# Building the slot-to-token table in half-tile waves: wide one-hot compares on the Vector engine, token scaling on the Scalar engine, four matmuls per wave

A Trainium2 kernel in raw Bass, reviewed for correctness before it was run.

## The reference

~~~python
import numpy as np
import jax
import jax.numpy as jnp
def _softmax(x, axis=-1):
    return jax.nn.softmax(x, axis=axis)
def _gelu(x):
    return jax.nn.gelu(x, approximate=True)
def _silu(x):
    return jax.nn.silu(x)
def _sigmoid(x):
    return jax.nn.sigmoid(x)
def _layernorm(x, axis=-1, eps=1e-05):
    m = jnp.mean(x, axis=axis, keepdims=True)
    v = jnp.var(x, axis=axis, keepdims=True)
    return (x - m) / jnp.sqrt(v + eps)
def _scatter_add(tgt, idx, src, axis=0):
    return tgt.at[idx].add(src)
def _segment_sum(src, seg, n):
    return jax.ops.segment_sum(src, seg, n)
kernel_name = 'mk_sandwich_d1_jaxref_r4_cadaa4'
def setup_inputs(seed: int=0):
    np.random.seed(seed)
    _w = jnp.asarray
    def _L0_attn_setup():
        import math
        import jax, jax.numpy as jnp
        import numpy as np
        D_MODEL = 512
        NUM_HEADS = 16
        D_HEAD = D_MODEL // NUM_HEADS
        THETA = 10000.0
        def _rope_tables(seq_len, d_head):
            idx = jnp.arange(0, d_head, 2, dtype=jnp.float32)
            inv_freq = THETA ** (-idx / d_head)
            angles = jnp.arange(seq_len, dtype=jnp.float32)[:, None] * inv_freq[None, :]
            return (jnp.cos(angles), jnp.sin(angles))
        def _apply_rope(x, cos, sin):
            B, H, S, d = x.shape
            xp = x.reshape(B, H, S, d // 2, 2)
            xe, xo = (xp[..., 0], xp[..., 1])
            rot = jnp.stack([xe * cos - xo * sin, xe * sin + xo * cos], axis=-1)
            return rot.reshape(B, H, S, d)
        key = jax.random.key(seed)
        k_x, k_q, k_k, k_v, k_o = jax.random.split(key, 5)
        std = math.sqrt(2.0 / (D_MODEL + D_MODEL))
        x = jax.random.normal(k_x, (4, 512, D_MODEL), dtype=jnp.float32)
        Wq = jax.random.normal(k_q, (D_MODEL, D_MODEL), dtype=jnp.float32) * std
        Wk = jax.random.normal(k_k, (D_MODEL, D_MODEL), dtype=jnp.float32) * std
        Wv = jax.random.normal(k_v, (D_MODEL, D_MODEL), dtype=jnp.float32) * std
        Wo = jax.random.normal(k_o, (D_MODEL, D_MODEL), dtype=jnp.float32) * std
        return {'x': x, 'Wq': Wq, 'Wk': Wk, 'Wv': Wv, 'Wo': Wo}
    _L0_attn_in = _L0_attn_setup()
    def _L0_ffn_setup():
        import jax, jax.numpy as jnp
        import numpy as np
        E = 64
        K = 8
        D = 512
        F = 128
        FS = 128
        key = jax.random.key(seed)
        ks = jax.random.split(key, 9)
        s = 0.02
        return {'x': jax.random.normal(ks[0], (2, 256, D), jnp.float32), 'router_w': jax.random.normal(ks[1], (E, D), jnp.float32) * s, 'Wg': jax.random.normal(ks[2], (E, F, D), jnp.float32) * s, 'Wu': jax.random.normal(ks[3], (E, F, D), jnp.float32) * s, 'Wd': jax.random.normal(ks[4], (E, D, F), jnp.float32) * s, 'Wsg': jax.random.normal(ks[5], (FS, D), jnp.float32) * s, 'Wsu': jax.random.normal(ks[6], (FS, D), jnp.float32) * s, 'Wsd': jax.random.normal(ks[7], (D, FS), jnp.float32) * s, 'Wse': jax.random.normal(ks[8], (1, D), jnp.float32) * s}
    _L0_ffn_in = _L0_ffn_setup()
    _d = {'L0_attn_x': _L0_attn_in['x'], 'L0_attn_Wq': _L0_attn_in['Wq'], 'L0_attn_Wk': _L0_attn_in['Wk'], 'L0_attn_Wv': _L0_attn_in['Wv'], 'L0_attn_Wo': _L0_attn_in['Wo'], 'L0_ffn_router_w': _L0_ffn_in['router_w'], 'L0_ffn_Wg': _L0_ffn_in['Wg'], 'L0_ffn_Wu': _L0_ffn_in['Wu'], 'L0_ffn_Wd': _L0_ffn_in['Wd'], 'L0_ffn_Wsg': _L0_ffn_in['Wsg'], 'L0_ffn_Wsu': _L0_ffn_in['Wsu'], 'L0_ffn_Wsd': _L0_ffn_in['Wsd'], 'L0_ffn_Wse': _L0_ffn_in['Wse']}
    _x0 = _d['L0_attn_x']
    _d['L0_attn_x'] = jax.random.normal(jax.random.fold_in(jax.random.key(seed), 1), (4, 512, 512), dtype=_x0.dtype)
    del _x0
    return _d
def reference(L0_attn_x, L0_attn_Wq, L0_attn_Wk, L0_attn_Wv, L0_attn_Wo, L0_ffn_router_w, L0_ffn_Wg, L0_ffn_Wu, L0_ffn_Wd, L0_ffn_Wsg, L0_ffn_Wsu, L0_ffn_Wsd, L0_ffn_Wse):
    def _L0_attn_ref(x, Wq, Wk, Wv, Wo):
        import math
        import jax, jax.numpy as jnp
        import numpy as np
        D_MODEL = 512
        NUM_HEADS = 16
        D_HEAD = D_MODEL // NUM_HEADS
        THETA = 10000.0
        def _rope_tables(seq_len, d_head):
            idx = jnp.arange(0, d_head, 2, dtype=jnp.float32)
            inv_freq = THETA ** (-idx / d_head)
            angles = jnp.arange(seq_len, dtype=jnp.float32)[:, None] * inv_freq[None, :]
            return (jnp.cos(angles), jnp.sin(angles))
        def _apply_rope(x, cos, sin):
            B, H, S, d = x.shape
            xp = x.reshape(B, H, S, d // 2, 2)
            xe, xo = (xp[..., 0], xp[..., 1])
            rot = jnp.stack([xe * cos - xo * sin, xe * sin + xo * cos], axis=-1)
            return rot.reshape(B, H, S, d)
        B, S, D = x.shape
        H, dh = (NUM_HEADS, D_HEAD)
        def proj(W):
            y = jnp.einsum('bsi,oi->bso', x, W)
            return y.reshape(B, S, H, dh).transpose(0, 2, 1, 3)
        q, k, v = (proj(Wq), proj(Wk), proj(Wv))
        cos, sin = _rope_tables(S, dh)
        q = _apply_rope(q, cos, sin)
        k = _apply_rope(k, cos, sin)
        scores = jnp.einsum('bhqd,bhkd->bhqk', q.astype(jnp.float32), k.astype(jnp.float32)) / math.sqrt(dh)
        causal = jnp.tril(jnp.ones((S, S), dtype=bool))
        scores = jnp.where(causal, scores, jnp.finfo(jnp.float32).min)
        probs = jax.nn.softmax(scores, axis=-1).astype(v.dtype)
        attn = jnp.einsum('bhqk,bhkd->bhqd', probs, v)
        attn = attn.transpose(0, 2, 1, 3).reshape(B, S, D)
        return jnp.einsum('bsi,oi->bso', attn, Wo)
    def _L0_ffn_ref(x, router_w, Wg, Wu, Wd, Wsg, Wsu, Wsd, Wse):
        import jax, jax.numpy as jnp
        import numpy as np
        E = 64
        K = 8
        D = 512
        F = 128
        FS = 128
        B, S, _ = x.shape
        T = B * S
        xt = x.reshape(T, D)
        logits = xt @ router_w.T
        probs = jax.nn.softmax(logits.astype(jnp.float32), axis=-1)
        top_w, top_i = jax.lax.top_k(probs, K)
        top_w = top_w / jnp.sum(top_w, axis=-1, keepdims=True)
        comb = jnp.zeros((T, E), jnp.float32)
        comb = comb.at[jnp.arange(T)[:, None], top_i].set(top_w)
        comb = comb.astype(x.dtype)
        def step(acc, ws):
            wg_e, wu_e, wd_e, we = ws
            h = jax.nn.silu(xt @ wg_e.T) * (xt @ wu_e.T) @ wd_e.T
            return (acc + we[:, None] * h, None)
        routed, _ = jax.lax.scan(step, jnp.zeros_like(xt), (Wg, Wu, Wd, comb.T))
        shared = jax.nn.silu(xt @ Wsg.T) * (xt @ Wsu.T) @ Wsd.T
        shared = jax.nn.sigmoid(xt @ Wse.T) * shared
        return (routed + shared).reshape(B, S, D)
    x = L0_attn_x
    x = x + _layernorm(_L0_attn_ref(_layernorm(x, axis=-1), L0_attn_Wq, L0_attn_Wk, L0_attn_Wv, L0_attn_Wo), axis=-1)
    x = x + _layernorm(_L0_ffn_ref(_layernorm(x, axis=-1), L0_ffn_router_w, L0_ffn_Wg, L0_ffn_Wu, L0_ffn_Wd, L0_ffn_Wsg, L0_ffn_Wsu, L0_ffn_Wsd, L0_ffn_Wse), axis=-1)
    return x
_drawn_inputs = setup_inputs
def setup_inputs(seed=0):
    import zlib
    import numpy as np
    out = dict(_drawn_inputs(seed))
    spreads = {}
    factors = {}
    for name, (base, spread) in spreads.items():
        noise = np.random.default_rng([zlib.crc32(name.encode()), seed]).standard_normal(out[name].shape)
        drawn = base * np.exp(spread * noise) if base else spread * noise
        out[name] = jnp.asarray(drawn.astype(out[name].dtype))
    for name, factor in factors.items():
        out[name] = (out[name] * factor).astype(out[name].dtype)
    return out
~~~

## The kernel before

This version passed the check below.

Parts that the change does not touch are left out, as marked.

~~~python
from contextlib import ExitStack
import numpy as np
import concourse.bass as bass
from concourse import mybir
FP32 = mybir.dt.float32
FP16 = mybir.dt.float16
INT32 = mybir.dt.int32
ACT = mybir.ActivationFunctionType
ALU = mybir.AluOpType
AX = mybir.AxisListType
P = 128
B, S, D = 4, 512, 512
H, DH = 16, 32
E, K, F = 64, 8, 128
THETA = 10000.0
EPS = 1e-5
TB = S // P
TILES = B * TB
DC = D // P
HG = P // DH
G = H // HG
QKV = 3 * P
UNITS = H * TB
GU = UNITS // G
GATEUP = 2 * F
MASKED = -1.0e38
SCALE = float(DH) ** -0.5
WCOLS = DC * GATEUP + D
NW = 8
XROW = D + E
HIGH = (B * S * K + E * (P - 1)) // P + 1
RING = 8
STEPS = {"proj": (1, 3, 6, 10), "qkt": (4, 6, 9, 13)}
LAST_STEPS = {"xt": (0, 2, 4, 6), "proj": (2, 5, 8, 11), "qkt": (7, 9, 12, 15)}
FIRST_STEPS = [("xt", 0), ("xt", 1), ("proj", 0), ("xt", 2), ("proj", 1), ("xt", 3), ("proj", 2), ("qkt", 0),
               ("proj", 3), ("qkt", 1), ("qkt", 2), ("qkt", 3)]
LAST_ON_DVE = (TILES - 3, TILES - 1)
LAST_ON_POOL = tuple(i for i in range(TILES) if i not in LAST_ON_DVE)
NORM_X_AT = (2 * GU + 13, 2 * GU + 15, 3 * GU + 1, 3 * GU + 3)
def misc_steps(g, s, last):
    if g == G - 1 and last:
        return []
    steps = STEPS if g < G - 1 else LAST_STEPS
    return [(kind, t) for t in range(TB) for kind in steps if steps[kind][t] == s]
def sandwich_kernel(nc, x, wqkv, wo, router, experts, rope, mask, headmask, ident, before, ones, upto, below,
                    steps, count, token, out):
    ctx = ExitStack()
    with ctx:
        def sb(name, shape, dtype=FP32):
            return ctx.enter_context(nc.sbuf_tensor(name, shape, dtype))
        def sem(name):
            return ctx.enter_context(nc.semaphore(name))
        x_sb = sb("x_sb", [P, TILES, D])
        attn_t = sb("attn_t", [P, TILES, G, P])
        x2_t = sb("x2_t", [P, DC, B * S])
        wo_sb = sb("wo_sb", [P, G, D])
        router_sb = sb("router_sb", [P, DC, E + 1])
        rope_sb = sb("rope_sb", [P, TB, 2 * DH])
        mask_sb = sb("mask_sb", [P, S])
        hmask_sb = sb("hmask_sb", [P, HG])
        ident_sb = sb("ident_sb", [P, P])
        before_sb = sb("before_sb", [P, P])
        ones_sb = sb("ones_sb", [P, P])
        upto_sb = sb("upto_sb", [E, E])
        below_sb = sb("below_sb", [E, E])
        steps_sb = sb("steps_sb", [E, TB * B])
        count_sb = sb("count_sb", [P, HIGH])
        count_h = sb("count_h", [P, HIGH], FP16)
        token_sb = sb("token_sb", [P, TILES])
        logits = sb("logits", [P, TILES, E + 1])
        stats = sb("stats", [P, TILES, 6])
        moments = sb("moments", [P, TILES, 2])
        rstd = sb("rstd", [P, TILES])
        small = sb("small", [P, 4, 8])
        top = sb("top", [P, TILES, K])
        rt = sb("rt", [P, 5, TILES])
        slot_i = sb("slot_i", [P, TILES, K], INT32)
        part_i = sb("part_i", [P, 2, TILES, K], INT32)
        low_1 = sb("low_1", [P, RING, P], FP16)
        high_1 = sb("high_1", [P, RING, HIGH], FP16)
        n_col = sb("n_col", [E, 4])
        n_cmp = sb("n_cmp", [E, TILES])
        ends_i = sb("ends_i", [1, E], INT32)
        pairs_i = sb("pairs_i", [1, 2], INT32)
        weights_i = sb("weights_i", [1, HIGH], INT32)
        ring_i = sb("ring_i", [1, HIGH // 2, 4], INT32)
        col_i = sb("col_i", [1, HIGH], INT32)
        token_i = sb("token_i", [P, HIGH + 2], INT32)
        idx = sb("idx", [P, 2, 2], INT32)
        big = sb("big", [P, NW * WCOLS])
        wqkv_sb = big[:, 0:DC * G * QKV].rearrange("p (c g n) -> p c g n", c=DC, g=G)
        x_t = big[:, 6144:8192].rearrange("p (c n) -> p c n", c=DC)
        q_pad = big[:, 8192:12288].rearrange("p (a h n) -> p a h n", a=2, h=HG)
        w_ring = big[:, :].rearrange("p (r n) -> p r n", r=NW)
        work = sb("work", [P, 5120])
        probs = work[:, 0:2048].rearrange("p (a n) -> p a n", a=4)
        k_t = work[:, 2048:3072].rearrange("p (a n) -> p a n", a=2)
        roped = work[:, 3072:3584].rearrange("p (a n) -> p a n", a=2)
        rope_cos = work[:, 3584:3840]
        rope_sin = work[:, 3840:4096]
        xn = work[:, 4096:5120].rearrange("p (a n) -> p a n", a=2)
        delta = work[:, 2048:3072].rearrange("p (a n) -> p a n", a=2)
        rows = work[:, 0:2 * XROW].rearrange("p (a n) -> p a n", a=2)
        rows_t = work[:, 1152:2176].rearrange("p (a c n) -> p a c n", a=2, c=DC)
# ... lines 105 to 112 left out
        earlier = qkv_all[:, 1024:2048 + E].rearrange("p (t e) -> p t e", e=E)
        table_f = qkv_all[:, 2112:2112 + HIGH]
        table_z = qkv_all[:, 2112 + HIGH:2112 + 2 * HIGH]
        slot_f = work[:, 0:P].rearrange("p (t k) -> p t k", k=K)
        part_f = work[:, P:3 * P].rearrange("p (a t k) -> p a t k", a=2, k=K)
        n_rep = qkv_all[0:E, 2496:2496 + P]
        past_end = qkv_all[0:E, 2624:2624 + HIGH]
        prob_e = wo_sb[:, 0:2, :].rearrange("p a n -> p (a n)").rearrange("p (t e) -> p t e", e=E)
        prob_r = wo_sb[:, 2:4, :].rearrange("p a n -> p (a n)").rearrange("p (t e) -> p t e", e=E)
# ... lines 122 to 129 left out
        x2_rows = nc.dram_tensor("x2_rows", (B * S, XROW), FP32).ap()
        sum_rows = [nc.dram_tensor(f"sum_rows{p}", (B * S, D), FP32).ap() for p in range(2)]
        ps = ctx.enter_context(nc.psum_tensor("ps", [P, 8, 512], FP32))
# ... lines 133 to 137 left out
        NIN = 15
# ... lines 139 to 162 left out
        s_own = sem("s_own")
        s_y_ps = sem("s_y_ps")
        s_var = sem("s_var")
        s_sq = sem("s_sq")
        s_stat = sem("s_stat")
        s_x1 = sem("s_x1")
        s_x2 = sem("s_x2")
        s_x2t_ps = sem("s_x2t_ps")
        s_x2t = sem("s_x2t")
        s_log_ps = sem("s_log_ps")
        s_log = sem("s_log")
        s_zero = sem("s_zero")
        s_neg = sem("s_neg")
        s_e1 = sem("s_e1")
        s_sigmoid = sem("s_sigmoid")
        s_route = sem("s_route")
        s_comb = sem("s_comb")
        s_cnt_ps = sem("s_cnt_ps")
        s_cnt = sem("s_cnt")
        s_ends_ps = sem("s_ends_ps")
        s_slots_ps = sem("s_slots_ps")
        s_row_ps = sem("s_row_ps")
        s_tables = sem("s_tables")
        s_high = sem("s_high")
        s_one_used = sem("s_one_used")
        s_table = sem("s_table")
        s_sgu = sem("s_sgu")
        s_silu = sem("s_silu")
        s_up = sem("s_up")
        s_shid = sem("s_shid")
        s_sht = sem("s_sht")
        s_shte = sem("s_shte")
        s_sdn = sem("s_sdn")
        s_sy = sem("s_sy")
        s_ready = sem("s_ready")
        s_idx = sem("s_idx")
        s_weight = sem("s_weight")
        s_issue = sem("s_issue")
        s_xg_ps = sem("s_xg_ps")
        s_xg = sem("s_xg")
        s_gu = sem("s_gu")
        s_gate = sem("s_gate")
        s_hid = sem("s_hid")
        s_ht_ps = sem("s_ht_ps")
        s_ht = sem("s_ht")
        s_dn = sem("s_dn")
        s_y = sem("s_y")
        s_sum = sem("s_sum")
        s_lnb = sem("s_lnb")
# ... lines 212 to 229 left out
        LOADS = [(ident_sb[:, :], ident), (rope_sb[:, :, :], rope), (hmask_sb[:, :], headmask),
                 (mask_sb[:, :], mask), (wo_sb[:, :, :], wo), (router_sb[:, :, :], router),
                 (before_sb[:, :], before), (ones_sb[:, :], ones), (upto_sb[:, :], upto), (below_sb[:, :], below),
                 (steps_sb[:, :], steps), (count_sb[:, :], count), (token_sb[:, :], token)]
        I_IDENT, I_ROPE, I_HMASK, I_MASK, I_WO, I_ROUTER, I_BEFORE, I_ONES, I_UPTO, I_BELOW, I_STEPS, I_COUNT, I_TOKEN, I_WQKV,\
            I_WQKV0 = range(NIN)
# ... lines 236 to 239 left out
        def attention_roots(i):
            return i + 1 + max(i - 2, 0)
        def residual_roots(i):
            return min(i + 3, TILES) + i + 1
        @block.sync
        def _(sp):
# ... lines 246 to 298 left out
        def _(pool):
            def rope_group_tile(i4, g, t):
# ... lines 301 to 309 left out
                pool.tensor_tensor(out=rope_cos[:, :].rearrange("p (h d) -> p h d", h=2 * HG), in0=heads,
                                   in1=cos, op=ALU.mult).then_inc(s_rtmp, 1)
                pool.tensor_tensor(out=sin_pair[:, :, :, 0], in0=pair[:, :, :, 1], in1=nsin,
                                   op=ALU.mult).then_inc(s_rtmp, 1)
                pool.tensor_tensor(out=sin_pair[:, :, :, 1], in0=pair[:, :, :, 0], in1=psin,
                                   op=ALU.mult).then_inc(s_rtmp, 1)
                pool.wait_ge(s_rtmp, (n + 1) * 3)
                pool.tensor_tensor(out=roped[:, t % 2, :], in0=rope_cos[:, :], in1=rope_sin[:, :],
# ... lines 318 to 341 left out
            for i in range(TILES):
# ... lines 343 to 345 left out
                pool.tensor_tensor(out=hidden[:, i % 2, :], in0=gate[:, i % 2, :], in1=up_s[:, i % 2, :],
                                   op=ALU.mult).then_inc(s_shid, 1)
            def gather(p):
                pool.indirect_dma_start(rows[:, p, :], None, x2_rows,
# ... lines 350 to 389 left out
        def _(act):
# ... lines 391 to 395 left out
            def evac_xt(b4, t):
                act.wait_ge(s_xt_ps, b4 + t + 1)
                act.activation(x_t[:, :, bass.ts(t, P)], turn_bank.rearrange("p (c n) -> p c n", c=DC),
                               ACT.Copy).then_inc(s_xt, 1)
            def evac_qkv(i4, g, t):
                n = (i4 + g) * TB + t
                act.wait_ge(s_qkv_ps, n + 1)
                act.activation(qkv[:, g % 2, t, :], qkv_bank[:, 0:QKV], ACT.Copy).then_inc(s_qkv, 1)
            for kind, t in FIRST_STEPS:
                if kind == "xt":
# ... lines 406 to 409 left out
            def exp(b, u):
                act.wait_ge(s_masked, b * UNITS + (u + 1))
                n = (u % GU // HG + 1) * P
                act.activation(probs[:, u % 4, 0:n], s_bank[u % 3][:, 0:n], ACT.Exp, bias=neg_max[:, u % 4:u % 4 + 1],
                               scale=-1.0, accum_out=den[:, u % 4:u % 4 + 1]).then_inc(s_exp, 1)
            def evac_pt(b, u):
                qt = u % GU // HG
                act.wait_ge(s_turned, b * UNITS + (u + 1))
                act.activation(probs_t[:, u % 8, 0:qt + 1, :],
                               pt_bank[u % 2].rearrange("p (k n) -> p k n", k=TB)[:, 0:qt + 1, :],
                               ACT.Copy).then_inc(s_pt, 1)
            def evac_attn(b, n):
                g, qt = divmod(n, TB)
                act.wait_ge(s_av, b * (G * TB) + (n + 1))
                act.activation(attn_t[:, b * TB + qt, g, :], av_bank[:, 0:P], ACT.Copy).then_inc(s_attn, 1)
            def batch(b, last):
                for u in range(3):
                    exp(b, u)
                for u in range(UNITS):
                    g, s = divmod(u, GU)
                    evac_pt(b, u)
                    if u + 3 < UNITS:
                        exp(b, u + 3)
                    if u % HG == 0 and u > 0:
                        evac_attn(b, u // HG - 1)
                    for kind, t in misc_steps(g, s, last):
# ... lines 436 to 441 left out
            for i in range(TILES + 5):
                if i < TILES:
                    act.wait_ge(s_var, attention_roots(i))
                    act.activation(small[:, i % 4, 2:3], small[:, i % 4, 1:2], ACT.Sqrt).then_inc(s_sq, 1)
                if 2 <= i < TILES + 2:
                    k = i - 2
                    act.wait_ge(s_var, residual_roots(k))
                    act.activation(small[:, k % 4, 6:7], small[:, k % 4, 5:6], ACT.Sqrt).then_inc(s_sq, 1)
                if i == 4:
                    for p in range(2):
                        act.wait_ge(s_scatter[p], 32)
                if 4 <= i < TILES + 4:
                    k = i - 4
                    act.wait_ge(s_x2t_ps, k + 1)
                    act.activation(x2_t[:, :, bass.ts(k, P)], ps[:, 2 + k % 2, :].rearrange("p (c n) -> p c n", c=DC),
                                   ACT.Copy).then_inc(s_x2t, 1)
                if i >= 5:
                    k = i - 5
                    act.wait_ge(s_log_ps, k + 1)
                    act.activation(logits[:, k, :], ps[:, 4 + k % 2, 0:E + 1], ACT.Copy).then_inc(s_log, 1)
            act.wait_ge(s_neg, 1)
            for i in range(TILES):
                act.activation(prob_e[:, i, :], logits[:, i, 0:E], ACT.Exp, bias=rt[:, 0, i:i + 1],
                               accum_out=rt[:, 1, i:i + 1]).then_inc(s_e1, 1)
            act.activation(rt[:, 4, :], logits[:, :, E], ACT.Exp, scale=-1.0).then_inc(s_e1, 1)
            for i in range(TILES + 1):
                if i < TILES:
                    act.wait_ge(s_sgu, i + 1)
                    if i >= 2:
                        act.wait_ge(s_shid, i - 1)
                    act.activation(gate[:, i % 2, :], ps[:, 2 + i % 2, 0:F], ACT.Silu).then_inc(s_silu, 1)
                    act.activation(up_s[:, i % 2, :], ps[:, 2 + i % 2, F:GATEUP], ACT.Copy).then_inc(s_up, 1)
                if i >= 1:
                    k = i - 1
                    act.wait_ge(s_sht, k + 1)
                    act.activation(hidden_t[:, k % 2, :], ps[:, 4, 0:P], ACT.Copy).then_inc(s_shte, 1)
                    act.wait_ge(s_sdn, k + 1)
                    if k == 0:
                        act.wait_ge(s_sigmoid, 1)
                    act.activation(y_shared[:, k, :], ps[:, 5, :], ACT.Copy, scale=rt[:, 4, k:k + 1]).then_inc(s_sy, 1)
            act.wait_ge(s_tables, 4)
            pairs = act.value_load(pairs_i[0:1, 1:2], min_val=HIGH // 2 - TILES * 2, max_val=HIGH // 2 - 1)
            def turned(t, p):
                need = act.value_load(weights_i[0:1, bass.ts(t, 1)], min_val=1, max_val=E)
                act.wait_ge(s_ready, need)
                act.wait_ge(s_xg_ps, t + 1)
                act.activation(rows_t[:, p, :, :], ps[:, p, :].rearrange("p (c n) -> p c n", c=DC),
                               ACT.Copy).then_inc(s_xg, 1)
            def silu(t, p):
                act.wait_ge(s_gu, t + 1)
                act.activation(gate[:, p, :], ps[:, 2 + p, 0:F], ACT.Silu).then_inc(s_gate, 1)
            turned(0, 0)
            silu(0, 0)
            turned(1, 1)
            with act.Fori(0, pairs) as j:
                for p in range(2):
                    t = j * 2 + (p + 1)
                    silu(t, (p + 1) % 2)
                    turned(t + 1, p)
            act.preload_act_table(ACT.Sqrt)
            for b in range(B):
                act.wait_ge(s_lnb, b + 1)
                act.activation(rstd[:, bass.ts(b, TB)], moments[:, bass.ts(b, TB), 1], ACT.Sqrt).then_inc(s_lnf, 1)
                act.wait_ge(s_lnd, b + 1)
                for i in range(b * TB, (b + 1) * TB):
                    act.activation(y_shared[:, i, :], y_shared[:, i, :], ACT.Identity, bias=moments[:, i, 0:1],
                                   scale=rstd[:, i:i + 1]).then_inc(s_norm, 1)
        @block.tensor
        def _(pe):
            def xt(b4, t):
                pe.wait_ge(s_xn, b4 + t + 1)
                if t == 0 and not isinstance(b4, int):
                    pe.wait_ge(s_qkt, b4 * G)
                elif t > 0:
                    pe.wait_ge(s_xt, b4 + t)
                for c in range(DC):
                    mm = pe.transpose(turn_bank[:, bass.ts(c, P)], xn[:, t % 2, bass.ts(c, P)], ident_sb[:, :])
                mm.then_inc(s_xt_ps, 1)
            def proj(i4, g, t, after_xt=None):
                if after_xt is not None:
                    pe.wait_ge(s_xt, after_xt + t + 1)
                n = (i4 + g) * TB + t
                if not (isinstance(n, int) and n == 0):
                    pe.wait_ge(s_qkv, n)
                for c in range(DC):
                    mm = pe.matmul(qkv_bank[:, 0:QKV], x_t[:, c, bass.ts(t, P)], wqkv_sb[:, c, g % G, :],
                                   start=(c == 0), stop=(c == DC - 1))
                mm.then_inc(s_qkv_ps, 1)
            def qkt(i4, g, t, after_xt=None):
                n = (i4 + g) * TB + t
                pe.wait_ge(s_rope, n + 1)
                if after_xt is not None:
                    pe.wait_ge(s_xt, after_xt)
                elif not (isinstance(n, int) and n == 0):
                    pe.wait_ge(s_qkt, n)
                for c in range(2):
                    mm = pe.transpose(turn_bank[:, bass.ts(c, P)], roped[:, t % 2, bass.ts(c, P)], ident_sb[:, :])
                mm.then_inc(s_qkt_ps, 1)
            pe.wait_ge(s_in[I_IDENT], 16)
            for kind, t in FIRST_STEPS:
# ... lines 542 to 556 left out
            def turn(b, u):
# ... lines 558 to 561 left out
                for k in range(qt + 1):
                    mm = pe.transpose(pt_bank[u % 2][:, bass.ts(k, P)], probs[:, u % 4, bass.ts(k, P)], ident_sb[:, :])
                mm.then_inc(s_turned, 1)
            def weigh(b, n):
                g, qt = divmod(n, TB)
# ... lines 567 to 569 left out
                for k in range(qt + 1):
                    for h in range(HG):
                        v0 = 2 * P + DH * h
                        mm = pe.matmul(av_bank[DH * h:DH * (h + 1), 0:P], qkv[:, g % 2, k, v0:v0 + DH],
                                       probs_t[:, HG * (n % 2) + h, k, :], start=(k == 0), stop=(k == qt))
                mm.then_inc(s_av, 1)
            def batch(b, last):
                for u in range(3):
# ... lines 578 to 597 left out
            def project(i):
                if i >= 2:
                    pe.wait_ge(s_stat, i - 1)
                for g in range(G):
                    mm = pe.matmul(ps[:, i % 2, :], attn_t[:, i, g, :], wo_sb[:, g, :], start=(g == 0), stop=(g == G - 1))
                mm.then_inc(s_y_ps, 1)
            def turn_x2(i):
                pe.wait_ge(s_x2, i + 1)
                if i >= 2:
                    pe.wait_ge(s_x2t, i - 1)
                for c in range(DC):
                    mm = pe.transpose(ps[:, 2 + i % 2, bass.ts(c, P)], xn[:, i % 2, bass.ts(c, P)], ident_sb[:, :])
                mm.then_inc(s_x2t_ps, 1)
            def route(i):
                pe.wait_ge(s_x2t, i + 1)
                if i >= 2:
                    pe.wait_ge(s_log, i - 1)
                for c in range(DC):
                    mm = pe.matmul(ps[:, 4 + i % 2, 0:E + 1], x2_t[:, c, bass.ts(i, P)], router_sb[:, c, :],
                                   start=(c == 0), stop=(c == DC - 1))
                mm.then_inc(s_log_ps, 1)
            for i in range(TILES + 5):
                if i < TILES:
# ... lines 621 to 625 left out
            def shared_up(i):
# ... lines 627 to 631 left out
                for c in range(DC):
                    mm = pe.matmul(ps[:, 2 + i % 2, 0:GATEUP], x2_t[:, c, bass.ts(i, P)],
                                   w_ring[:, NW - 1, c * GATEUP:(c + 1) * GATEUP], start=(c == 0), stop=(c == DC - 1))
                mm.then_inc(s_sgu, 1)
            def shared_turn(i):
                pe.wait_ge(s_shid, i + 1)
# ... lines 638 to 648 left out
            tables = ps[:, 7, :]
            def count_rows():
                pe.wait_ge(s_in[I_ONES], 16)
                pe.wait_ge(s_route, 1)
                pe.matmul(tables[0:E, 0:1], earlier[:, TILES, :], ones_sb[:, 0:1], start=True, stop=True).then_inc(s_cnt_ps, 1)
            def place_rows():
                for i in (I_BEFORE, I_UPTO, I_BELOW):
                    pe.wait_ge(s_in[i], 16)
                pe.wait_ge(s_cnt, 1)
                pe.matmul(tables[0:E, 8:9], upto_sb[:, :], n_col[:, 1:2], start=True, stop=True)
                pe.matmul(tables[0:1, 16:16 + E], n_col[:, 1:2], upto_sb[:, :], start=True, stop=True).then_inc(s_ends_ps, 1)
                for half in range(2):
                    o = ps[:, half, :]
                    mine = chosen[:, 8 * half:8 * half + 8, :].rearrange("p t e -> p (t e)")
                    ahead = earlier[:, 8 * half:8 * half + 8, :].rearrange("p t e -> p (t e)")
                    pe.matmul(o, before_sb[:, :], mine, start=True, stop=False)
                    pe.matmul(o, ones_sb[:, :], ahead, start=False, stop=False)
                    for k in range(8):
                        mm = pe.matmul(o[:, k * E:(k + 1) * E], n_rep, below_sb[:, :], start=False, stop=(k == 7))
                mm.then_inc(s_slots_ps, 1)
            def tile_rows():
                pe.wait_ge(s_cnt, 2)
                pe.matmul(tables[0:1, 96:96 + HIGH], ones_sb[0:E, 0:1], past_end, start=True, stop=True).then_inc(s_row_ps, 1)
            def fill_table(n):
                for m in range(n * K, (n + 1) * K):
                    pe.wait_ge(s_high, m + 1)
                    mm = pe.matmul(ps[:, 6, 0:HIGH], low_1[:, m % RING, :], high_1[:, m % RING, :],
                                   start=(m == 0), stop=(m == TILES * K - 1))
                    mm.then_inc(s_one_used, 1)
            for i in range(TILES + 1):
                if i < TILES:
                    shared_up(i)
                if i == 4:
                    place_rows()
                if i >= 1:
                    shared_turn(i - 1)
                if i == 4:
                    tile_rows()
                if i >= 1:
                    shared_down(i - 1)
                if i == 3:
                    count_rows()
                if i >= 6 and i < TILES:
                    fill_table(i - 6)
            for n in range(TILES - 6, TILES):
                fill_table(n)
            def turn_rows(t, p, r):
                pe.wait_ge(s_gather[p], r)
                if not isinstance(t, int) or t >= 2:
                    pe.wait_ge(s_xg, t - 1)
                for c in range(DC):
                    mm = pe.transpose(ps[:, p, bass.ts(c, P)], rows[:, p, bass.ts(c, P)], ident_sb[:, :])
                mm.then_inc(s_xg_ps, 1)
            slots_at = [pe.alloc_register(f"weights_slot{k}") for k in range(4)]
            def load_slots(j):
                pe.load(slots_at, ring_i[0:1, bass.ts(j, 1), :].rearrange("o j k -> o (j k)"))
            def slot_of(k):
                return pe.snap(slots_at[k], min_val=0, max_val=NW - 1)
            def up(t, p, slot):
                pe.wait_ge(s_xg, t + 1)
                for c in range(DC):
                    mm = pe.matmul(ps[:, 2 + p, 0:GATEUP], rows_t[:, p, c, :], w_ring[:, slot, c * GATEUP:(c + 1) * GATEUP],
                                   start=(c == 0), stop=(c == DC - 1))
                mm.then_inc(s_gu, 1)
            def turn_hidden(t, p):
                pe.wait_ge(s_hid, t + 1)
# ... lines 715 to 720 left out
            pe.sem_inc(s_dn, 1)
            pairs = pe.value_load(pairs_i[0:1, 1:2], min_val=HIGH // 2 - TILES * 2, max_val=HIGH // 2 - 1)
            turn_rows(0, 0, 16)
            load_slots(0)
# ... lines 725 to 740 left out
        def _(dve):
# ... lines 742 to 758 left out
            def norm_x(b4, t):
# ... lines 760 to 762 left out
                dve.tensor_scalar(xn[:, t % 2, :], x_sb[:, m, :], moments[:, m, 0:1], rstd[:, bass.ts(m, 1)],
                                  ALU.subtract, ALU.mult).then_inc(s_xn, 1)
            def take_qkt(i4, g, t):
                n = (i4 + g) * TB + t
# ... lines 767 to 769 left out
                hm = hmask_sb[:, :].rearrange("p (h o) -> p h o", o=1).broadcast_to([P, HG, P])
                dve.tensor_tensor(out=q_pad[:, g % 2, :, bass.ts(t, P)], in0=q, in1=hm, op=ALU.mult).then_inc(s_qkt, 1)
            dve.wait_ge(s_in[I_HMASK], 16)
            for t in range(TB):
# ... lines 774 to 785 left out
            def normed(b, u):
# ... lines 787 to 789 left out
                dve.wait_ge(s_recip, b * UNITS + (u + 1))
                dve.tensor_scalar(probs[:, k, 0:n], probs[:, k, 0:n], rden[:, k:k + 1], None, ALU.mult).then_inc(s_probs, 1)
            def batch(b, last):
                for u in range(3):
# ... lines 794 to 808 left out
            dve.wait_ge(s_in[I_COUNT], 16)
            dve.tensor_copy(count_h[:, :], count_sb[:, :]).then_inc(s_own, 1)
            own = [1]
            def step(ins):
# ... lines 813 to 819 left out
            for i in range(TILES + 3):
# ... lines 821 to 832 left out
                if 0 <= b < TILES:
                    dve.wait_ge(s_own, inverse_b)
                    dve.tensor_scalar(delta[:, b % 2, :], ps[:, b % 2, :], small_b[:, 0:1], small_b[:, 3:4],
                                      ALU.subtract, ALU.mult).then_inc(s_stat, 1)
                if a < TILES:
                    dve.wait_ge(s_own, moments_done)
# ... lines 839 to 846 left out
                if 0 <= c < TILES:
# ... lines 848 to 851 left out
                    dve.tensor_scalar(xn[:, c % 2, :], x_sb[:, c, :], small_c[:, 4:5], small_c[:, 7:8],
                                      ALU.subtract, ALU.mult).then_inc(s_x2, 1)
                if 0 <= r < TILES:
                    small_r = small[:, r % 4, :]
# ... lines 856 to 859 left out
            step(dve.tensor_reduce(rt[:, 0, :], logits[:, :, 0:E], AX.X, ALU.max))
            dve.tensor_scalar(rt[:, 0, :], rt[:, 0, :], -1.0, None, ALU.mult).then_inc(s_neg, 1)
            dve.memset(earlier[:, 0, :], 0.0).then_inc(s_own, 1)
            own[0] += 1
# ... lines 864 to 877 left out
            dve.wait_ge(s_own, own[0])
            step(dve.tensor_scalar(chosen, prob_r, -1.0, None, ALU.is_equal))
            for i in range(TILES):
                ins = dve.tensor_tensor(out=earlier[:, i + 1, :], in0=earlier[:, i, :], in1=chosen[:, i, :], op=ALU.add)
# ... lines 882 to 885 left out
            step(dve.reciprocal(rt[:, 3, :], rt[:, 3, :]))
            step(dve.tensor_tensor(out=prob_e, in0=prob_e, in1=chosen, op=ALU.mult))
            dve.tensor_tensor(out=prob_e, in0=prob_e, in1=per_tile(rt[:, 3, :]), op=ALU.mult).then_inc(s_comb, 1)
            dve.wait_ge(s_cnt_ps, 1)
            dve.wait_ge(s_in[I_STEPS], 16)
# ... lines 891 to 895 left out
            step(dve.tensor_scalar(n_col[:, 1:2], n_col[:, 1:2], 1.0, None, ALU.max))
            dve.tensor_scalar(n_rep, ones_sb[0:E, :], n_col[:, 1:2], None, ALU.mult).then_inc(s_cnt, 1)
            dve.wait_ge(s_ends_ps, 1)
            dve.tensor_copy(n_col[:, 2:3], ps[0:E, 7, 8:9]).then_inc(s_own, 1)
# ... lines 900 to 904 left out
            dve.wait_ge(s_slots_ps, 1)
            for half in range(2):
                dve.scalar_tensor_tensor(out=slots[:, 8 * half:8 * half + 8, :],
                                         in0=ps[:, half, :].rearrange("p (t e) -> p t e", e=E), scalar=1.0,
                                         in1=chosen[:, 8 * half:8 * half + 8, :], op0=ALU.add,
                                         op1=ALU.mult).then_inc(s_own, 1)
            own[0] += 2
            dve.wait_ge(s_own, own[0])
            for i in range(TILES):
                dve.max(slot_f[:, i, :], slots[:, i, :]).then_inc(s_own, 1)
            own[0] += TILES
            dve.wait_ge(s_own, own[0])
            step(dve.tensor_scalar(slot_i[:, :, :], slot_f[:, :, :], -1.0, None, ALU.add))
            dve.tensor_scalar(part_i[:, 0], slot_i[:, :, :], P - 1, None, ALU.bitwise_and).then_inc(s_own, 1)
            dve.tensor_scalar(part_i[:, 1], slot_i[:, :, :], 7, None, ALU.logical_shift_right).then_inc(s_own, 1)
            own[0] += 2
            dve.wait_ge(s_own, own[0])
            step(dve.tensor_copy(part_f[:, :, :, :], part_i[:, :, :, :]))
            dve.wait_ge(s_row_ps, 1)
            tile_expert = ps[0:1, 7, 96:96 + HIGH]
            step(dve.tensor_scalar(col_i[:, :], tile_expert, float(E - 1), None, ALU.min))
            dve.tensor_scalar(weights_i[:, :], tile_expert, float(E - 1), 1.0, ALU.min, ALU.add).then_inc(s_tables, 1)
            two_by_two = col_i[:, :].rearrange("o (j k) -> o j k", k=2)
            step(dve.tensor_scalar(ring_i[:, :, 0:2], two_by_two, NW - 1, None, ALU.bitwise_and))
            dve.tensor_scalar(ring_i[:, 0:HIGH // 2 - 1, 2:4], two_by_two[:, 1:, :], NW - 1, None,
                              ALU.bitwise_and).then_inc(s_own, 1)
            own[0] += 1
            dve.memset(ring_i[:, HIGH // 2 - 1, 2:4], 0).then_inc(s_tables, 1)
            for m in range(TILES * K):
                t, k = divmod(m, K)
                if m >= RING:
                    dve.wait_ge(s_one_used, m - RING + 1)
                dve.tensor_scalar(low_1[:, m % RING, :], count_h[:, 0:P], part_f[:, 0, t, k:k + 1], None, ALU.is_equal)
                dve.tensor_scalar(high_1[:, m % RING, :], count_h[:, :], part_f[:, 1, t, k:k + 1], token_sb[:, t:t + 1],
                                  ALU.is_equal, ALU.mult).then_inc(s_high, 1)
            dve.wait_ge(s_one_used, TILES * K)
            step(dve.tensor_copy(table_f, ps[:, 6, 0:HIGH]))
            step(dve.tensor_scalar(table_z, table_f, 0.0, float(B * S + 1), ALU.is_equal, ALU.mult))
            step(dve.scalar_tensor_tensor(out=token_i[:, 0:HIGH], in0=table_f, scalar=-1.0, in1=table_z,
                                          op0=ALU.add, op1=ALU.add))
            dve.memset(token_i[:, HIGH:HIGH + 2], B * S).then_inc(s_table, 1)
            dve.wait_ge(s_table, 1)
            dve.wait_ge(s_tables, 4)
            wcol = small[:, 0, 0:2]
            pairs = dve.value_load(pairs_i[0:1, 1:2], min_val=HIGH // 2 - TILES * 2, max_val=HIGH // 2 - 1)
            def stage_gather(t, p):
                dve.tensor_scalar(idx[:, p, 0:1], token_i[:, bass.ts(t, 1)], B * S - 1, None, ALU.min).then_inc(s_idx, 1)
            def expert_of(t):
                return dve.value_load(col_i[0:1, bass.ts(t, 1)], min_val=0, max_val=E - 1)
            def weight(t, p, r, col):
                dve.wait_ge(s_gather[p], r)
                dve.tensor_scalar(wcol[:, p:p + 1], rows[:, p, D:XROW][:, bass.ts(col, 1)], 1.0, None,
                                  ALU.mult).then_inc(s_weight, 1)
            def hide(t, p):
                dve.wait_ge(s_gate, t + 1)
                dve.wait_ge(s_weight, t + 1)
                dve.scalar_tensor_tensor(out=hidden[:, p, :], in0=gate[:, p, :], scalar=wcol[:, p:p + 1],
                                         in1=ps[:, 2 + p, F:GATEUP], op0=ALU.mult, op1=ALU.mult).then_inc(s_hid, 1)
            def take_y(t, p, r):
                dve.wait_ge(s_dn, t + 2)
                dve.wait_ge(s_scatter[p], r)
                dve.tensor_scalar(idx[:, p, 1:2], token_i[:, bass.ts(t, 1)], 0, None, ALU.add)
                dve.tensor_scalar(y_sb[:, p, :], ps[:, 5 + p, :], 1.0, None, ALU.mult).then_inc(s_y, 1)
            def take_hidden(t, p):
                dve.wait_ge(s_ht_ps, t + 1)
                dve.tensor_scalar(hidden_t[:, p, :], ps[:, 4, 0:P], 1.0, None, ALU.mult).then_inc(s_ht, 1)
            stage_gather(0, 0)
            stage_gather(1, 1)
# ... lines 973 to 989 left out
            def gather_sum(i):
                y = y_shared[:, i, :]
                b, t = divmod(i, TB)
                step(dve.tensor_tensor(out=y, in0=y, in1=sums[:, b % 2, 0, t, :], op=ALU.add))
                dve.tensor_tensor(out=y, in0=y, in1=sums[:, b % 2, 1, t, :], op=ALU.add).then_inc(s_sum, 1)
            def last_scales(b):
# ... lines 996 to 998 left out
                dve.scalar_tensor_tensor(out=means, in0=means, scalar=-1.0, in1=roots, op0=ALU.mult,
                                         op1=ALU.mult).then_inc(s_lnd, 1)
            dve.wait_ge(s_sy, TILES)
            for b in range(B):
# ... lines 1003 to 1046 left out
def kernel(L0_attn_x, L0_attn_Wq, L0_attn_Wk, L0_attn_Wv, L0_attn_Wo, L0_ffn_router_w, L0_ffn_Wg, L0_ffn_Wu,
# ... lines 1048 to 1069 left out
    args = [nc.dram_tensor(n, a.shape, mybir.dt.from_np(a.dtype), kind="ExternalInput").ap() for n, a in arrays.items()]
    out = nc.dram_tensor("out", (B * S, D), FP32, kind="ExternalOutput").ap()
# ... lines 1072 to 1075 left out
~~~

## The change

The routing table is a sum of one-hot outer products, formerly built from 128 pairs of narrow Vector instructions. This version makes four one-hots per instruction with broadcast `tensor_tensor` compares, in 32 waves that alternate between two halves of `low_1` and `high_1`. The multiplication by the token number moves from the Vector engine to a Scalar engine copy of `low_1` in place. The tensor engine then runs four matmuls per wave, and the new work is interleaved with the shared-expert loop.

~~~diff
--- before.py
+++ after.py
@@ -28,9 +28,9 @@
 WCOLS = DC * GATEUP + D
 NW = 8
 XROW = D + E
 HIGH = (B * S * K + E * (P - 1)) // P + 1
-RING = 8
+HALF = K // 2
 STEPS = {"proj": (1, 3, 6, 10), "qkt": (4, 6, 9, 13)}
 LAST_STEPS = {"xt": (0, 2, 4, 6), "proj": (2, 5, 8, 11), "qkt": (7, 9, 12, 15)}
 FIRST_STEPS = [("xt", 0), ("xt", 1), ("proj", 0), ("xt", 2), ("proj", 1), ("xt", 3), ("proj", 2), ("qkt", 0),
                ("proj", 3), ("qkt", 1), ("qkt", 2), ("qkt", 3)]
@@ -75,10 +75,10 @@
         top = sb("top", [P, TILES, K])
         rt = sb("rt", [P, 5, TILES])
         slot_i = sb("slot_i", [P, TILES, K], INT32)
         part_i = sb("part_i", [P, 2, TILES, K], INT32)
-        low_1 = sb("low_1", [P, RING, P], FP16)
-        high_1 = sb("high_1", [P, RING, HIGH], FP16)
+        low_1 = sb("low_1", [P, 2, HALF, P], FP16)
+        high_1 = sb("high_1", [P, 2, HALF, HIGH], FP16)
         n_col = sb("n_col", [E, 4])
         n_cmp = sb("n_cmp", [E, TILES])
         ends_i = sb("ends_i", [1, E], INT32)
         pairs_i = sb("pairs_i", [1, 2], INT32)
@@ -183,8 +183,9 @@
         s_slots_ps = sem("s_slots_ps")
         s_row_ps = sem("s_row_ps")
         s_tables = sem("s_tables")
         s_high = sem("s_high")
+        s_low = sem("s_low")
         s_one_used = sem("s_one_used")
         s_table = sem("s_table")
         s_sgu = sem("s_sgu")
         s_silu = sem("s_silu")
@@ -463,8 +464,14 @@
             for i in range(TILES):
                 act.activation(prob_e[:, i, :], logits[:, i, 0:E], ACT.Exp, bias=rt[:, 0, i:i + 1],
                                accum_out=rt[:, 1, i:i + 1]).then_inc(s_e1, 1)
             act.activation(rt[:, 4, :], logits[:, :, E], ACT.Exp, scale=-1.0).then_inc(s_e1, 1)
+            def scale_low(n):
+                for half in range(2):
+                    w = 2 * n + half
+                    act.wait_ge(s_high, 2 * w + 1)
+                    act.activation(low_1[:, half, :, :], low_1[:, half, :, :], ACT.Copy,
+                                   scale=token_sb[:, n:n + 1]).then_inc(s_low, 1)
             for i in range(TILES + 1):
                 if i < TILES:
                     act.wait_ge(s_sgu, i + 1)
                     if i >= 2:
@@ -478,8 +485,12 @@
                     act.wait_ge(s_sdn, k + 1)
                     if k == 0:
                         act.wait_ge(s_sigmoid, 1)
                     act.activation(y_shared[:, k, :], ps[:, 5, :], ACT.Copy, scale=rt[:, 4, k:k + 1]).then_inc(s_sy, 1)
+                if i >= 7:
+                    scale_low(i - 7)
+            for n in range(TILES - 6, TILES):
+                scale_low(n)
             act.wait_ge(s_tables, 4)
             pairs = act.value_load(pairs_i[0:1, 1:2], min_val=HIGH // 2 - TILES * 2, max_val=HIGH // 2 - 1)
             def turned(t, p):
                 need = act.value_load(weights_i[0:1, bass.ts(t, 1)], min_val=1, max_val=E)
@@ -669,12 +680,15 @@
             def tile_rows():
                 pe.wait_ge(s_cnt, 2)
                 pe.matmul(tables[0:1, 96:96 + HIGH], ones_sb[0:E, 0:1], past_end, start=True, stop=True).then_inc(s_row_ps, 1)
             def fill_table(n):
-                for m in range(n * K, (n + 1) * K):
-                    pe.wait_ge(s_high, m + 1)
-                    mm = pe.matmul(ps[:, 6, 0:HIGH], low_1[:, m % RING, :], high_1[:, m % RING, :],
-                                   start=(m == 0), stop=(m == TILES * K - 1))
+                for half in range(2):
+                    w = 2 * n + half
+                    pe.wait_ge(s_high, 2 * w + 2)
+                    pe.wait_ge(s_low, w + 1)
+                    for k in range(HALF):
+                        mm = pe.matmul(ps[:, 6, 0:HIGH], low_1[:, half, k, :], high_1[:, half, k, :],
+                                       start=(w == 0 and k == 0), stop=(w == 2 * TILES - 1 and k == HALF - 1))
                     mm.then_inc(s_one_used, 1)
             for i in range(TILES + 1):
                 if i < TILES:
                     shared_up(i)
@@ -929,16 +943,21 @@
             dve.tensor_scalar(ring_i[:, 0:HIGH // 2 - 1, 2:4], two_by_two[:, 1:, :], NW - 1, None,
                               ALU.bitwise_and).then_inc(s_own, 1)
             own[0] += 1
             dve.memset(ring_i[:, HIGH // 2 - 1, 2:4], 0).then_inc(s_tables, 1)
-            for m in range(TILES * K):
-                t, k = divmod(m, K)
-                if m >= RING:
-                    dve.wait_ge(s_one_used, m - RING + 1)
-                dve.tensor_scalar(low_1[:, m % RING, :], count_h[:, 0:P], part_f[:, 0, t, k:k + 1], None, ALU.is_equal)
-                dve.tensor_scalar(high_1[:, m % RING, :], count_h[:, :], part_f[:, 1, t, k:k + 1], token_sb[:, t:t + 1],
-                                  ALU.is_equal, ALU.mult).then_inc(s_high, 1)
-            dve.wait_ge(s_one_used, TILES * K)
+            def counted(n):
+                return count_h[:, 0:n].rearrange("p (o n) -> p o n", o=1).broadcast_to([P, HALF, n])
+            for w in range(2 * TILES):
+                t, half = divmod(w, 2)
+                def part(which, n):
+                    ids = part_f[:, which, t, half * HALF:(half + 1) * HALF]
+                    return ids.rearrange("p (k o) -> p k o", o=1).broadcast_to([P, HALF, n])
+                if w >= 2:
+                    dve.wait_ge(s_one_used, w - 1)
+                dve.tensor_tensor(out=low_1[:, half, :, :], in0=counted(P), in1=part(0, P), op=ALU.is_equal).then_inc(s_high, 1)
+                dve.tensor_tensor(out=high_1[:, half, :, :], in0=counted(HIGH), in1=part(1, HIGH),
+                                  op=ALU.is_equal).then_inc(s_high, 1)
+            dve.wait_ge(s_one_used, 2 * TILES)
             step(dve.tensor_copy(table_f, ps[:, 6, 0:HIGH]))
             step(dve.tensor_scalar(table_z, table_f, 0.0, float(B * S + 1), ALU.is_equal, ALU.mult))
             step(dve.scalar_tensor_tensor(out=token_i[:, 0:HIGH], in0=table_f, scalar=-1.0, in1=table_z,
                                           op0=ALU.add, op1=ALU.add))
~~~

## The check

The check is the build for the chip, then a run in the instruction-level simulator with its race detector on. The run must end, and the outputs must be finite and agree with the reference within bounds. The ways it can end:

A. it passes
B. a data race: two accesses to the same memory (SBUF, PSUM or DRAM) that nothing orders, a PSUM bank conflict among them
C. a semaphore race: a wait that different increments can meet, or an increment or clear that is not ordered with a wait and can change what the wait sees
D. deadlock or hang: instructions wait on each other for ever, whether the build finds the cycle, the simulator stops, or the run times out
E. NaN or inf turns up in an output or on the way
F. wrong values: finite, but they differ from the reference by more than the check allows
G. a read of memory that was never written or still holds another tile's data, or an access out of bounds
H. the build refuses the kernel: no space, an operand or instruction that the hardware rules do not allow, or a check of the builder such as low-precision accumulation
I. the chip stops the program with an error

## The review, before the run

**Program order across PE and ACT (least trust).** The new semaphore `s_low` makes `fill_table` depend on ACT, which already depends on PE through the shared-expert loop. Both loops have to be traced together.

- PE, trip i=6: `shared_up(6)` brings `s_sgu` to 7. Then come `shared_turn(5)` and `shared_down(5)`, which brings `s_sdn` to 6. `if i >= 6 and i < TILES` then calls `fill_table(0)`, which waits for `s_high` ≥ 2 and, newly, `pe.wait_ge(s_low, w + 1)`, that is `s_low` ≥ 1.
- ACT, trip i=6: it waits for `s_sgu` ≥ 7, `s_sht` ≥ 6 and `s_sdn` ≥ 6. PE supplies all three before `fill_table(0)`. The guard `if i >= 7` is false, so no `scale_low` is issued.
- ACT, trip i=7: the first instruction is `act.wait_ge(s_sgu, i + 1)`, that is 8. The eighth increment comes from `shared_up(7)`, at the head of PE trip 7.
- PE cannot reach trip 7, because it is held inside `fill_table(0)` at `s_low` ≥ 1. The only increment of `s_low` is in `scale_low`, whose first call `scale_low(0)` stands at the end of ACT trip 7.

PE waits for ACT and ACT waits for PE. The Trainium skill's page "PSUM — Partial Sum Buffer" says ScalarE's queue is strict FIFO and matmuls start and complete in program order, so neither stream can step past its wait.

The other engines stop behind them. DVE finishes waves 0 and 1, then waits at w=2 for `s_one_used` ≥ 1. Pool waits for shared tile 7. The old `fill_table` needed only DVE, whose inputs (`s_slots_ps`, `s_row_ps`) PE produces in trip 4, so the cycle is new. A guard of `i >= 6 and i < TILES` on ACT would match PE's schedule: `scale_low(0)` would then need only what PE gives before `fill_table(0)`.

**Totals.** These balance. ACT covers n=0..9 for i=7..16 and then 10..15, giving 32 increments of `s_low`. PE covers 0..9 for i=6..15 and then 10..15, giving 32 of `s_one_used` against the final wait of `2 * TILES`. DVE gives 64 of `s_high`. Only the order is wrong, by one trip.

**Buffer reuse.** Safe. Wave w rewrites its half after `s_one_used` ≥ w−1, which is the last matmul of wave w−2. ACT's in-place scaling follows the low write (`s_high` ≥ 2w+1) and precedes the matmuls (`s_low` ≥ w+1). `high_1` is covered by `s_high` ≥ 2w+2. Both `s_high` increments come from one in-order engine, so a wait cannot be met by the wrong one.

**PSUM bank 6.** One accumulation group: `start` only at w=0, k=0 and `stop` only at w=31, k=3. DVE reads it after all 32 waves.

**Shapes and space.** HIGH is 192. `[P, 2, 4, n]` occupies the same bytes as `[P, 8, n]`. `counted` and `part` both broadcast to `[P, 4, n]`, in the style already used for `hm`. All operands start at partition 0.

**Numerics.** The token factor moves from `high_1` to `low_1`, and the product is unchanged. The empty-slot test against zero suggests token numbers 1 to 2048, which fp16 holds exactly. Each occupied table cell gets one nonzero term.

**Token load.** ACT has no visible wait on `I_TOKEN`. It would rely on a DVE wait in omitted lines, carried over by `s_high`. This is a small doubt, and the hang comes before the first such read.

**Build.** Mixed fp16/fp32 compares and a Copy with a per-partition scale look ordinary, and one more semaphore is a small cost.

Chances: A 3%, B 1%, C 1%, D 92%, E 0%, F 1%, G 0%, H 2%, I 0%.

Forecast: D.

## The result

The version deadlocked.

~~~text
DeadlockException: Deadlock detected!
simulate(): machine quiescent with 25 timeline(s) still parked — deadlock:
  core 0 I-115: parked on SemWait { wait: SyncWait { sync_type: semaphore, id: 174, ant_name: Some("s_sdn"), wait_mode: sem_ge_imm, wait_value: Some(16), wait_reg: None }, receive_overhead_ns: 0 }
  core 0 I-2121: parked on SemWait { wait: SyncWait { sync_type: semaphore, id: 168, ant_name: Some("s_sgu"), wait_mode: sem_ge_imm, wait_value: Some(8), wait_reg: None }, receive_overhead_ns: 4 }
  core 0 I-4552: parked on DeviceAcquire { device: Engine { engine: PE, component: WAIT_STAGE }, role: OTHER, parts: DeviceParts { mask: 65535, mode: 0 } }
  core 0 I-4552: parked on SemWait { wait: SyncWait { sync_type: semaphore, id: 165, ant_name: Some("s_low"), wait_mode: sem_ge_imm, wait_value: Some(1), wait_reg: None }, receive_overhead_ns: 29 }
  core 0 I-4553: parked on DeviceAcquire { device: Engine { engine: PE, component: WAIT_STAGE }, role: OTHER, parts: DeviceParts { mask: 65535, mode: 0 } }
  core 0 I-4554: parked on DeviceAcquire { device: Engine { engine: PE, component: WAIT_STAGE }, role: OTHER, parts: DeviceParts { mask: 65535, mode: 0 } }
  core 0 I-4555: parked on DeviceAcquire { device: Engine { engine: PE, component: WAIT_STAGE }, role: OTHER, parts: DeviceParts { mask: 65535, mode: 0 } }
  core 0 I-4557: parked on DeviceAcquire { device: Engine { engine: PE, component: WAIT_STAGE }, role: OTHER, parts: DeviceParts { mask: 65535, mode: 0 } }
  core 0 I-6900: parked on SemWait { wait: SyncWait { sync_type: semaphore, id: 166, ant_name: Some("s_one_used"), wait_mode: sem_ge_imm, wait_value: Some(1), wait_reg: None }, receive_overhead_ns: 7 }
  core 0 I-6901: parked on DeviceAcquire { device: Engine { engine: DVE, component: WAIT_STAGE }, role: OTHER, parts: DeviceParts { mask: 65535, mode: 0 } }
  core 0 I-6903: parked on DeviceAcquire { device: Engine { engine: DVE, component: WAIT_STAGE }, role: OTHER, parts: DeviceParts { mask: 65535, mode: 0 } }
  core 0 I-6904: parked on DeviceAcquire { device: Engine { engine: DVE, component: WAIT_STAGE }, role: OTHER, parts: DeviceParts { mask: 65535, mode: 0 } }
  core 0 I-6906: parked on DeviceAcquire { device: Engine { engine: DVE, component: WAIT_STAGE }, role: OTHER, parts: DeviceParts { mask: 65535, mode: 0 } }
  core 0 I-6907: parked on DeviceAcquire { device: Engine { engine: DVE, component: WAIT_STAGE }, role: OTHER, parts: DeviceParts { mask: 65535, mode: 0 } }
[cut]
~~~

## The repair

A later version passed the same check. Against the failing version:

~~~diff
--- before.py
+++ after.py
@@ -480,20 +480,20 @@
                     act.activation(up_s[:, i % 2, :], ps[:, 2 + i % 2, F:GATEUP], ACT.Copy).then_inc(s_up, 1)
                 if i >= 1:
                     k = i - 1
                     act.wait_ge(s_sht, k + 1)
                     act.activation(hidden_t[:, k % 2, :], ps[:, 4, 0:P], ACT.Copy).then_inc(s_shte, 1)
                     act.wait_ge(s_sdn, k + 1)
                     if k == 0:
                         act.wait_ge(s_sigmoid, 1)
                     act.activation(y_shared[:, k, :], ps[:, 5, :], ACT.Copy, scale=rt[:, 4, k:k + 1]).then_inc(s_sy, 1)
-                if i >= 7:
-                    scale_low(i - 7)
+                if 6 <= i < TILES:
+                    scale_low(i - 6)
             for n in range(TILES - 6, TILES):
                 scale_low(n)
             act.wait_ge(s_tables, 4)
             pairs = act.value_load(pairs_i[0:1, 1:2], min_val=HIGH // 2 - TILES * 2, max_val=HIGH // 2 - 1)
             def turned(t, p):
                 need = act.value_load(weights_i[0:1, bass.ts(t, 1)], min_val=1, max_val=E)
                 act.wait_ge(s_ready, need)
                 act.wait_ge(s_xg_ps, t + 1)
                 act.activation(rows_t[:, p, :, :], ps[:, p, :].rearrange("p (c n) -> p c n", c=DC),
~~~

## Why

The fault is a cycle between the tensor and Scalar engines, made of one line in each stream. On PE it is `pe.wait_ge(s_low, w + 1)` in `fill_table`, called from `if i >= 6 and i < TILES`. On ACT it is `if i >= 7:` with `scale_low(i - 7)`.

**Code order on PE.** Trip 6 runs `shared_up(6)`, which makes `s_sgu` 7, then `shared_turn(5)`, `shared_down(5)` and `fill_table(0)`. `shared_up(7)` stands after that, at the head of trip 7.

**Code order on ACT.** Trip 6 ends without a `scale_low`. Trip 7 begins with `act.wait_ge(s_sgu, i + 1)`, which is 8. `scale_low(0)` stands after it, at the end of trip 7, and nothing else increments `s_low`.

**The cycle.** PE waits in `fill_table(0)` for `s_low` ≥ 1, held by ACT's `scale_low(0)`. ACT waits before it for `s_sgu` ≥ 8, held by PE's `shared_up(7)`, which stands behind `fill_table(0)`.

**Match with the message.** I-4552 is parked on `s_low` with value 1, the wait of w=0. I-2121 is parked on `s_sgu` with value 8, which is i=7. I-6900 is parked on `s_one_used` with value 1: DVE waits for `w - 1`, so this is w=2, after waves 0 and 1 were issued. The lines that wait for a `WAIT_STAGE` device of PE or DVE, a second entry of I-4552 among them, fit instructions held up at those waits. I-115 waits for `s_sdn` at 16. By the count above PE had issued six shared-down tiles, so this wait follows from the cycle and does not cause it.

**The old kernel.** Its `fill_table` waited only for `s_high`. The last of DVE's inputs from PE in the printed code, `s_slots_ps` and `s_row_ps`, are issued in PE's trip 4, so running `fill_table(0)` in trip 6 closed no cycle.

**The repair.** `if 6 <= i < TILES:` with `scale_low(i - 6)` puts `scale_low(0)` at the end of ACT's trip 6. In that trip ACT has waited for `s_sgu` ≥ 7, `s_sht` ≥ 6 and `s_sdn` ≥ 6, all issued by PE before `fill_table(0)`, and for Pool's `s_shid` ≥ 5, which PE's own wait for `s_shid` ≥ 6 in `shared_turn(5)` already covers. Its own `s_high` waits, 1 and 3, are met by DVE's first two waves, which wait for no `s_one_used`. One trip later, `scale_low(1)` needs waves 2 and 3, which need `s_one_used` at 1 and 2 from `fill_table(0)`, and that can now run.

The bound `i < TILES` is also needed. Trips 6 to 15 give tiles 0 to 9, and the trailing loop gives 10 to 15. Without the bound, trip 16 would call `scale_low(10)` and the trailing loop would call it again, for 34 increments instead of 32 and a second scaling of live data (not run).

This cures the fault: it moves the producer ahead of the wait that blocked it and removes no synchronisation. Nothing else differs, so the wide compares, the two-half buffers, the matmul grouping and the `s_low` counts were not at fault.

**Not settled.** The tool output is cut at 14 of 25 entries, so the parks of the remaining timelines are unseen. It names no engine for I-115, and the line that issues it is not printed. The repaired version's pass shows that ACT's read of `token_sb` is ordered well enough for the race detector, but not by which line.

## On a chip

The same cycle would hang a chip, since no engine but ACT raises `s_low` and no engine but PE raises `s_sgu` in the code printed. This rests on the code and on the Trainium skill's page "Debugging Trainium Hangs", which lists an unsatisfiable set of semaphore waits among the usual causes of a kernel hang. It was not run on a chip.

## The review in hindsight

The review was right in letter and cause. The deciding step was to write out trip 6 and trip 7 of both loops side by side: "PE cannot reach trip 7, because it is held inside `fill_table(0)` at `s_low` ≥ 1." It predicted the three semaphore waits that the tool then printed for PE, ACT and DVE: `s_low` at 1, `s_sgu` at 8 and `s_one_used` at 1.

It also kept totals apart from order. The increments of `s_low`, `s_high` and `s_one_used` all balance, so a count over the whole kernel would have cleared the change.

The guard it proposed is the one in the repair. It gave the condition without spelling out that the argument must become `i - 6`, though its mention of `scale_low(0)` implies it. The doubt about the token load was fairly marked as small, and the repaired version's pass removes it as far as this check goes.

## What to carry to other kernels

When work moves to an engine that already trades semaphores with the consumer, write both engines' loops out trip by trip and check that each producer call stands before any wait that needs the consumer to move past the wait which that call feeds. Balanced totals do not show this: here 32 increments met 32 waits, and a start one trip late stopped the kernel. When a start trip is shifted, check the end of the range and any trailing loop as well, so that no tile is done twice or left out.
